# A change to a kernel

A Trainium2 kernel in raw Bass. Each change is traced through the code before it is run; then its result is given, and at the end why.

## The inputs

From the reference program:

~~~python
kernel_name = 'mk_decoder_postln_d1_seqx_r4_9c2466'
~~~

The reference program's inputs, by name, type and shape:

~~~text
x: float32 [4, 512, 512]
ctx_1024: float32 [4, 512, 256]
L0_attn_Wq: float32 [512, 512]
L0_attn_bq: float32 [512]
L0_attn_Wk: float32 [512, 512]
L0_attn_bk: float32 [512]
L0_attn_Wv: float32 [512, 512]
L0_attn_bv: float32 [512]
L0_attn_Wo: float32 [512, 512]
L0_attn_bo: float32 [512]
L0_xattn_Wq: float32 [128, 256]
L0_xattn_bq: float32 [128]
L0_xattn_Wk: float32 [128, 256]
L0_xattn_bk: float32 [128]
L0_ffn_w_gate: float32 [2048, 512]
L0_ffn_w_up: float32 [2048, 512]
L0_ffn_w_down: float32 [512, 2048]
~~~

## The kernel

This version passes the check below. Parts that the changes do not touch are left out, as marked.

~~~python
from contextlib import ExitStack
import numpy as np
import concourse.bass as bass
from concourse import mybir
F32 = mybir.dt.float32
F32R = mybir.dt.float32r
ALU = mybir.AluOpType
ACT = mybir.ActivationFunctionType
AX = mybir.AxisListType
P = 128
B, S, E = 4, 512, 512
H, D = 16, 32
CTX, DK = 256, 128
HID = 2048
ST = S // P
KT = E // P
CT = CTX // P
G = H // 4
TILES = 16
SLOTS = G * TILES
PROBS = 4
HT = HID // P
EPS = 1e-5
# ... lines 24 to 30 stand in the diff
NH = PAIRS * HT
NR = 2
ROTATE, ADD, SPLIT_QK = 1, 3, 5
AV, RECIPS, NORMALIZE, SPLIT_O = 20, 21, 25, 26
# ... lines 35 to 42 stand in the diff
         (("t", 3), 250, (4,), 2), (("a", 3), 252, (4,), 1)]
CHAINS = ("m0:0 c2:3 c3:4 m1:1 AV r15:0 t4:5 t5:6 m2:7 e4:3 e5:4 m3:0 e6:1 e7:2 c4:5 c5:6 t6:7 t7:3 a4:4 a5:0 o12:1 a6:2 a7:5 o13:6 "
          "e8:7 e9:3 o14:4 e10:0 e11:1 m4:2 o15:5 t8:6 t9:7 a8:3 a9:4 m5:0 u0:1 u1:2 c6:5 c7:6 a10:7 a11:3 t10:4 t11:0 m6:1 "
          "u2:2 u3:5 e12:6 e13:7 m7:3 e14:4 e15:0 m8:1 u4:2 u5:5 t12:6 t13:7 t14:3 t15:4 u6:0 a12:1 a13:2 m9:5 u7:6 u8:7 "
          "a14:3 a15:4 m10:0 u9:1 u10:2 u11:5 m11:6 u12:7 u13:2 m12:3 m13:4 m14:0 m15:1")
LENGTHS = {"c": 6, "e": 3, "t": 2, "a": 2, "u": 2, "r": 2, "m": 12, "o": 12}
FIRST_PAIR = ([("X2", n) for n in range(ST)] + [("T", 0), ("T", 1), ("B22", 0), ("T", 2), ("T", 3), ("B22", 1)] +
              [("T", n) for n in range(4, 2 * ST)])
HOPS = {"c": ((1, 2, 3), (1, 4, 8)), "t": ((1, 2), (1, 4)), "a": ((1, 2), (1, 4)), "u": ((1, 2), (1, 4)),
        "e": ((1, 2, 3), (1, 5, 10)), "m": ((1, 2, 3), (1, 9, 15)), "o": ((1, 2, 3, 5), (1, 1, 9, 15)), "r": ((1,), (1,))}
OPERANDS = {"A11": 0, "A12": 1, "A22": 2, "S1": 3, "S2": 4, "S3": 5, "S4": 6}
PRODUCTS = {"p1": ("A11", "B11"), "p2": ("A12", "B21"), "p3": ("S4", "B22"), "p4": ("A22", "T4"),
            "p5": ("S1", "T1"), "p6": ("S2", "T2"), "p7": ("S3", "T3")}
ORDER = ("p1", "p6", "p7", "p2", "p5", "p4", "p3")
SECOND_PAIR = [(name, half) for name in ("B11", "T2", "T3", "B21", "T1", "T4", "B22") for half in range(2)]
TURN = HT - 1
ROOTS = {h: (2 * ST + 2 * (h - 2), 2 * ST + 2 * (h - 2) + 1) for h in range(2, 2 + ST)}
NORMS = {h + 1: tiles for h, tiles in ROOTS.items()}
# ... lines 61 to 69 left out
def pj_bank(key, start):
    return {"q": 0, "k": 1, "r": 1, "b": 1}.get(key[0], start % TILES // 12)
def in_bank(n):
    return 0 < n
def units():
    out = []
    for n in range(GROUPS):
        out.append((("q", n), TILES * n - 29, (3, 3, 3, 3)))
        out.append((("k", n), TILES * n - 24, (4, 4, 4)))
        out.append((("r", n), TILES * n + RECIPS, (4,)))
    out.append((("b", 0), 15, (1, 1, 1, 1)))
    for b in range(B):
        for s in range(ST):
            if b or s < 2:
                out.append((("v", ST * b + s), TILES * G * b - 21 + (0, 4, 16, 20)[s], (3, 3, 3, 3)))
            out.append((("o", ST * b + s), TILES * G * b + (75, 79, 91, 95)[s], (3, 3, 3, 3)))
# ... lines 86 to 112 left out
def turned(n, u, k):
    late = (6 if k < SPLIT_QK else 4) if (n, u) == (1, 1) else 0
    return ENDS["qk"[u], n] + k + late
# ... lines 116 to 120 left out
def program(nc, ctx, d, out):
    def sb(name, shape, dt=F32, on=ctx):
        return on.enter_context(nc.sbuf_tensor(name, shape, dt))
    def sem(name):
        return ctx.enter_context(nc.semaphore(name))
    ident, mhalf, pbias = sb("ident", [P, P]), sb("mhalf", [P, 1]), sb("pbias", [P, 2])
    emax, nemax, esum, erec = (sb(n, [P, KT]) for n in ("emax", "nemax", "esum", "erec"))
    stats2, mv2, veps2, rstd2 = ([sb(f"{n}2", [P, 2 * ST, w])] for n, w in (("stats", 6), ("mv", 2), ("veps", 1), ("rstd", 1)))
    with ExitStack() as first:
        wv_hi, wv_lo = (sb(n, [P, KT, E], F32R, first) for n in ("wv_hi", "wv_lo"))
        x_raw = sb("x_raw", [P, 2, S], F32, first)
        w_hi, w_lo = (sb(n, [P, G, 2, KT, P], F32R, first) for n in ("w_hi", "w_lo"))
        xT_hi, xT_lo = (sb(n, [P, KT, S], F32R, first) for n in ("xT_hi", "xT_lo"))
        vg0 = sb("vg0", [P, ST, E], F32, first)
        cos, sin = sb("cos", [P, S], F32, first), sb("sin", [P, S], F32, first)
        raw, swp = sb("raw", [P, 2, S], F32, first), sb("swp", [P, S], F32, first)
        qk_hi = sb("qk_hi", [P, 2, S], F32R, first)
        ks0, qs0 = sb("ks0", [P, 4, S], F32R, first), sb("qs0", [P, 4, S], F32R, first)
        qs1, ks1 = sb("qs1", [P, 4, S], F32R, first), sb("ks1", [P, 4, S], F32R, first)
        prob, pT = sb("prob", [P, PROBS, S], F32, first), sb("pT", [P, 4, 10 * P], F32, first)
# ... lines 141 to 143 left out
        oT_hi, oT_lo = sb("oT_hi", [P, G, S], F32R, first), sb("oT_lo", [P, G, S], F32R, first)
        o, rb = sb("heads", [P, S], F32, first), sb("rb", [P, ST, 4, D], F32, first)
        mask, bo = sb("mask", [P, S], F32, first), sb("bo", [P, E], F32, first)
        nmax, rsum, rrec = sb("nmax", [P, 2, TILES], F32, first), sb("rsum", [P, 2, ST, 4], F32, first), sb("rrec", [P, TILES], F32, first)
        bcol = sb("bcol", [P, 3 * G], F32, first)
        stats, mv = sb("stats", [P, ST, 6], F32, first), sb("mv", [P, ST, 2], F32, first)
        rstd, veps, nmr = (sb(n, [P, ST], F32, first) for n in ("rstd", "veps", "nmr"))
    vg, qs, ks = [vg0, vg1], [qs0, qs1], [ks0, ks1]
    def cross_set(on, m):
        raw = sb(f"c_raw{m}", [P, CT, S], F32, on)
        with ExitStack() as early:
            hi, lo = sb(f"c_hi{m}", [P, CT, S], F32R, early), sb(f"c_lo{m}", [P, CT, S], F32R, early)
        e = sb(f"e{m}", [P, KT, S], F32, on)
        qk = [sb(f"{n}{m}", [P, 2, S], F32R, on) for n in ("cqk_hi", "cqk_lo")]
        x1T, att = ([sb(f"{n}_{part}{m}", [P, KT, S], F32R, on) for part in ("hi", "lo")] for n in ("x1T", "att"))
        return raw, (hi, lo), e, qk, x1T, att
# ... lines 160 to 165 left out
    t3_next, p1 = sb("t3_next", [P, ST, 2 * P]), sb("p1", [P, S])
    u2, u3, th, half, gated, gated_b = (sb(n, [P, S]) for n in ("u2", "u3", "th", "half", "gated", "gated_b"))
# ... lines 168 to 172 left out
    gates = [[sb(f"g_hi{n}", [P, 4, S], F32R), sb(f"g_lo{n}", [P, 4, S], F32R)] for n in range(2)]
    xb.append(sb("xb3", [P, ST, E]))
    x2T, x3T, t12T, t34T = ([sb(f"{n}_{m}", [P, k, S], F32R) for m in ("hi", "lo")]
# ... lines 176 to 181 left out
    wop_hi, wop_lo = [wop_hi0, wop_hi1], [wop_lo0, wop_lo1]
    wanted = {"B11": (x2T, 0), "B21": (x2T, 2), "B22": (x3T, 0), "T1": (t12T, 0), "T2": (t12T, 2), "T3": (t34T, 0), "T4": (t34T, 2)}
    fresh = {"B11": (xb[2], 0), "B21": (xb[2], 2), "B22": (xb[3], 2), "T1": (tsum[0], 0), "T2": (tsum[1], 0),
             "T3": (t3_next, 0), "T4": (tsum[1], 0)}
    flat = pT[:].rearrange("p h n -> p (h n)")
    stage = {0: flat[:, 0:2 * KT * P], 1: flat[:, 6 * KT * P:8 * KT * P], 2: flat[:, 8 * KT * P:10 * KT * P],
             3: res[:].rearrange("p s e -> p (s e)")[:, 0:2 * KT * P], "v": flat[:, 2 * KT * P:6 * KT * P],
             "o": vg1[:].rearrange("p s e -> p (s e)")}
    pj = ctx.enter_context(nc.psum_tensor("pj", [P, 2, S], F32))
    with ExitStack() as first:
        ps = first.enter_context(nc.psum_tensor("ps", [P, 2, S], F32))
        pa, pb, pc, pv = (first.enter_context(nc.psum_tensor(n, [P, S], F32)) for n in ("pa", "pb", "pc", "pv"))
    pg, pu = ctx.enter_context(nc.psum_tensor("pg", [P, S], F32)), ctx.enter_context(nc.psum_tensor("pu", [P, S], F32))
# ... lines 195 to 201 stand in the diff
    w0_in = [sem(f"w0_in{u}") for u in range(2)]
    w_in = {n: sem(f"w_in_{n}") for n in (1, 2, 3, "v", "o")}
    w_hi_done = {n: sem(f"w_hi_done_{n}") for n in (0, 1, 2, 3, "v", "o")}
    w_lo_done = {n: sem(f"w_lo_done_{n}") for n in (0, 1, 2, 3, "v", "o")}
    x0_in = [sem(f"x0_in{k}") for k in range(KT)]
    x_in = [sem(f"x_in{n}") for n in range(2)]
    xhi_done, xlo_done = sem("xhi_done"), sem("xlo_done")
    pj_full = [sem(f"pj_full{n}") for n in range(8)]
# ... lines 210 to 218 stand in the diff
    rec_done, rb_done, av_done, o_done = (sem(f"{n}_done") for n in ("rec", "rb", "av", "o"))
    r_done = sem("r_done")
    ohi_done, olo_done = sem("ohi_done"), sem("olo_done")
    res_in, res_done = sem("res_in"), sem("res_done")
    z_done, stats_done, mv_done, veps_done, rstd_done, x1_done = (
        sem(f"{n}_done") for n in ("z", "stats", "mv", "veps", "rstd", "x1"))
    x1_stored, nmr_done, spread_done, bo_done = (sem(n) for n in ("x1_stored", "nmr_done", "spread_done", "bo_done"))
    mhalf_done = sem("mhalf_done")
    p_in, p_hi_done, p_lo_done = sem("p_in"), sem("p_hi_done"), sem("p_lo_done")
    c_in, x1_in = [sem(f"c_in{n}") for n in range(2)], [sem(f"x1_in{b}") for b in range(B)]
    chi_done, clo_done = sem("chi_done"), sem("clo_done")
    cqk_moved, cqkhi_done, cqklo_done = (sem(f"cqk{n}") for n in ("_moved", "hi_done", "lo_done"))
    emax_done, nemax_done, e_done, erec_done, att_done = (
        sem(n) for n in ("emax_done", "nemax_done", "e_done", "erec_done", "att_done"))
# ... lines 233 to 250 left out
    def pair_bank(h, name):
        return six[(len(ORDER) * h + ORDER.index(name)) % 6]
    def pair_gated(h, b):
        return [g[:, 2 * (h % 2) + b, :] for g in gates[h // 2 % 2]]
    def pair_down(h):
        return [w[:, h % 2, :] for w in downs[h // 2 % 2]]
    def made(h, name):
        return len(ORDER) * h + ORDER.index(name) + 1
    def twice(h, b):
        return 2 * h + b + 1
    def buffers_free(eng, h):
        if h >= 4:
            eng.wait_ge(part_full, 2 * ST * (h // 2 - 1))
# ... lines 264 to 269 stand in the diff
    def first_pair(n):
        what, s = FIRST_PAIR[n]
        if what == "X2":
            return [v[:, :, s * P:(s + 1) * P] for v in x2T], KT
        if what == "B22":
            return [v[:, :, 2 * s * P:2 * (s + 1) * P] for v in x3T], 2
        return [v[:, :, s // 2 * P:(s // 2 + 1) * P] for v in (t12T, t34T)[s % 2]], KT
    def second_pair(n):
        name, side = SECOND_PAIR[n]
        held, k = wanted[name]
        return [v[:, k:k + 2, 2 * side * P:2 * (side + 1) * P] for v in held]
    def emptied(eng, key):
        kind, n = key
        if kind in "qk" and in_bank(n):
            eng.wait_ge(sin_done, 2 * n + "qk".index(kind) + 1)
            return
        done = {"q": raw_done[0], "k": raw_done[1], "v": v_done, "b": bo_done, "r": r_done, "o": z_done,
                "c": cqk_moved, "e": e_done, "t": t1lo_done, "a": alo_done, "m": z2_done[0], "u": t2lo_done}[kind]
        eng.wait_ge(done, n + 1)
    def o_slot(n):
        return TILES * n + (SPLIT_O if n % G or n < G else SPLIT_O + 10)
    block = ctx.enter_context(nc.Block())
    @block.sync
    def _(sp):
        def load_w(n):
            src = {"v": d["w_v"], "o": d["wo"]}[n] if n in ("v", "o") else d["w_qk"][n * P:(n + 1) * P, :]
            sp.dma_start(stage[n], src).then_inc(w_in[n], 16)
        def load_x(n):
# ... lines 298 to 328 stand in the diff
                sp.wait_ge(xlo_done, B * KT)
                sp.dma_start(p_raw[:], d["w_ctx"]).then_inc(p_in, 16)
# ... lines 331 to 337 stand in the diff
        def features(b):
            sp.wait_ge(x1_stored, 16 * (b + 1))
            if b == 0:
                full(sp, ("k", GROUPS - 1))
            elif b == 1:
# ... lines 343 to 349 stand in the diff
        def weights(h):
            if h == 0:
                full(sp, ("c", 2 * B - 1))
            elif h == 1:
                full(sp, ("a", 3 * KT - 1))
                sp.wait_ge(cqklo_done, 2 * (B - 1))
            else:
                sp.wait_ge(woplo_done, 4 * (h - 1))
                sp.wait_ge(dnlo_done, h - 1)
            j = h % HT
            sp.dma_start(f_raw[h % NR][:], d["w_ffn"][j * P:(j + 1) * P, :]).then_inc(raw_in[h % NR], 16)
# ... lines 361 to 378 stand in the diff
                sp.dma_start(prob[:, k, :], d["xT"][k * P:(k + 1) * P, :]).then_inc(x0_in[k], 16)
        load_w("v")
# ... lines 381 to 403 stand in the diff
                load_x(KT * (b + 1) + LOAD_X.index(at))
            if t >= 0 and b < B and at == 45:
                if b:
                    sp.wait_ge(x1_stored, 16 * b)
                else:
                    sp.wait_ge(w_lo_done[3], 1)
                sp.dma_start(res[:], d["x"][b * P:(b + 1) * P, :]).then_inc(res_in, 16)
            for n in range(B):
                if t == LOAD_X1[n]:
                    features(n)
                if t == LOAD_CONTEXT[n]:
                    context(n)
            for h in range(4):
# ... lines 417 to 441 left out
    def _(pe):
        def products(key):
            kind, n = key
            if kind in "qk":
                u = "qk".index(kind)
                return [(w[:, n % G, u, k, :], x[:, k, :]) for k in range(KT)
# ... lines 448 to 470 left out
            if kind in "ta":
                of = xb[n // ST] if kind == "t" else e_of[n // ST % 2]
                return [(of[:, n % ST, k * P:(k + 1) * P], ident[:]) for k in range(KT)]
            if kind == "u":
                what, s = FIRST_PAIR[n]
                if what == "X2":
                    return [(xb[0][:, s, k * P:(k + 1) * P], ident[:]) for k in range(KT)]
                if what == "B22":
                    return [(xb[1][:, r, k * P:(k + 1) * P], ident[:]) for k in (2, 3) for r in (2 * s, 2 * s + 1)]
                sums = tsum[s // 2 % 2][:].rearrange("p o m -> p (o m)")
                return [(sums[:, (4 * (s % 2) + k) * P:(4 * (s % 2) + k + 1) * P], ident[:]) for k in range(4)]
            return [(rb[:, s, :, :].rearrange("p r d -> p (r d)"), ident[:]) for s in range(ST)]
        def inputs(key, i):
            kind, n = key
            if kind in "qkv":
                of = n // G if kind in "qk" else n // ST
                if i % 3 == 0:
                    pe.wait_ge(xhi_done, KT * of + i // 3 + 1)
                if i % 3 == 2:
                    pe.wait_ge(xlo_done, KT * of + i // 3 + 1)
            if kind in "qk" and i < 2 and n < G:
                pe.wait_ge((w_hi_done, w_lo_done)[i][n], 1 if n else "qk".index(kind) + 1)
            if kind == "v" and i % 3 < 2 and n == 0:
                pe.wait_ge((w_hi_done, w_lo_done)[i % 3]["v"], i // 3 + 1)
            if kind == "o" and i % 3 == 0:
                pe.wait_ge(w_hi_done["o"], i // 3 + 1)
                pe.wait_ge(w_lo_done["o"], i // 3 + 1)
                pe.wait_ge(ohi_done, G * (n // ST) + i // 3 + 1)
# ... lines 499 to 505 stand in the diff
                    pe.wait_ge(w_in["o"], 16)
                if kind == "c":
                    pe.wait_ge(p_lo_done, 1)
                    pe.wait_ge(clo_done, n // 2 + 1)
                if kind == "e":
                    pe.wait_ge(cqkhi_done, 2 * (n // KT) + 2)
                    pe.wait_ge(cqklo_done, 2 * (n // KT) + 2)
                if kind == "t":
                    pe.wait_ge(x1_in[n // ST], 16)
                if kind == "a":
                    pe.wait_ge(att_done, n + 1)
                if kind == "m":
# ... lines 518 to 527 left out
        def unit(key, first, count):
            at, index = PLACE[key]
            pairs = products(key)
            for i in range(first, first + count):
                if i == 0 and index:
                    emptied(pe, BANKS[at][index - 1])
                if i == 0 and at == 2:
                    pe.wait_ge(o_done, min((STARTS[key] - AV) // TILES + 1, GROUPS))
                if i == 0 and at in (3, 4) and index == 0:
                    pe.wait_ge(max_done, SCORES)
                if i == 0 and at in (5, 6, 7) and index == 0:
                    pe.wait_ge((a_moved, b_moved, c_moved)[at - 5], GROUPS * ST)
                inputs(key, i)
                if key[0] in "rtau":
                    mm = pe.transpose(over[at][:, i * P:(i + 1) * P], *pairs[i])
                else:
                    mm = pe.matmul(over[at], *pairs[i], start=i == 0, stop=i == len(pairs) - 1)
            if first + count == len(pairs):
                mm.then_inc(pj_full[at], 1)
# ... lines 547 to 557 stand in the diff
            pe.matmul(ps[:, t % 2, 0:w], qs[n % 2][:, r, s * P:(s + 1) * P], ks[n % 2][:, r, 0:w],
                      start=True, stop=True).then_inc(s_done, 1)
# ... lines 560 to 566 stand in the diff
            for k in range(s + 1):
                dst = (pb, pc, pb, pa)[s]
                c = (k if s else 3) * P
                mm = pe.transpose(dst[:, c:c + P], prob[:, t % PROBS, k * P:(k + 1) * P], ident[:])
            mm.then_inc(t_done, 1)
        def weighted(n):
            for moved in (a_moved, b_moved, c_moved):
                pe.wait_ge(moved, 4 * n + 4)
            pe.wait_ge(v_done, ST * (n // G) + ST)
            if n:
                pe.wait_ge(o_done, n)
            for key in BANKS[2]:
                if 0 < TILES * n + AV - STARTS[key] < TILES:
                    emptied(pe, key)
            for k, s, count, at in WEIGHTED:
                for r in range(4):
                    c = n % G * P + D * r
                    mm = pe.matmul(pv[D * r:D * r + D, s * P:(s + count) * P], vg[n // G % 2][:, k, c:c + D],
                                   pT[:, r, at * P:(at + count) * P], start=(k == 0), stop=(k == s + count - 1),
                                   tile_position=(0, D * r))
            mm.then_inc(av_done, 1)
        def three(dst, n, stationary, moving, first=True, final=True):
            for part, (a, c) in enumerate(((0, 0), (1, 0), (0, 1))):
                for k in range(n):
                    mm = pe.matmul(dst, stationary(k)[a], moving(k)[c], start=(first and part == 0 and k == 0),
                                   stop=(final and part == 2 and k == n - 1))
            return mm
        for t in range(BEGIN, END):
# ... lines 595 to 601 left out
            for n in range(GROUPS):
                if t == (TILES * n + AV if n < GROUPS - 1 else LAST_AV):
# ... lines 604 to 653 left out
        def renewed(n):
# ... lines 655 to 665 left out
            for j in range(4):
                mm = pe.transpose(pd[:, 2 + n % 2, j * P:(j + 1) * P], blocks[j], ident[:])
            mm.then_inc(t2_full, 1)
        def part(c, b, s, dst, first=True, final=True):
            cols = slice(s * P, (s + 1) * P)
            return three(dst, 2, lambda j: [g[:, cols] for g in pair_gated(2 * c + j, b)],
# ... lines 672 to 722 left out
    def _(act):
# ... lines 724 to 729 left out
        def split_x(n):
            k = n % KT
            if n < KT:
                act.wait_ge(x0_in[k], 16)
                act.copy(xT_hi[:, k, :], prob[:, k, :]).then_inc(xhi_done, 1)
            else:
                if k == 0:
                    full(act, ("k", n - 1))
                act.wait_ge(x_in[n % 2], 16 * ((n - KT) // 2 + 1))
                act.copy(xT_hi[:, k, :], x_raw[:, n % 2, :]).then_inc(xhi_done, 1)
        def project(key):
            kind, n = key
            src = over[PLACE[key][0]]
            full(act, key)
            if kind == "v":
# ... lines 745 to 754 stand in the diff
                act.activation(raw[:, u, :], src, ACT.Identity, bias=bcol[:, c:c + 1]).then_inc(raw_done[u], 1)
        def split_qk(n, u):
            act.wait_ge(rot_done, 2 * n + u + 1)
            act.copy(qk_hi[:, u, :], raw[:, u, :]).then_inc(qkhi_done, 1)
        def exp(t):
            n, i, s = t // TILES, t % TILES, ROW[t % ST]
            w = (s + 1) * P
            act.wait_ge(max_done, t + 1)
            act.activation(prob[:, t % PROBS, 0:w], prob[:, t % PROBS, 0:w], ACT.Exp, bias=nmax[:, n % 2, i:i + 1], scale=-1.0,
                           accum_out=rsum[:, n % 2, s, i // ST:i // ST + 1]).then_inc(exp_done, 1)
        def move_a(h):
            if h >= 4:
                act.wait_ge(av_done, h // 4)
# ... lines 768 to 770 left out
        def move_r(n):
            full(act, ("r", n))
# ... lines 773 to 779 left out
        def context_half(b):
# ... lines 781 to 783 left out
            if b >= 2:
                full(act, ("a", KT * (b - 1) - 1))
            act.wait_ge(c_in[b % 2], 16 * (b // 2 + 1))
            act.copy(c_parts[b % 2][0][:].rearrange("p k s -> p (k s)"), c_raw[b % 2][:].rearrange("p k s -> p (k s)")).then_inc(chi_done, 1)
        def context_move(n):
            full(act, ("c", n))
# ... lines 790 to 799 left out
        def t_half(kind, n):
            full(act, (kind, n))
            hi, done = {"t": (x1T[n // ST % 2][0], t1hi_done), "a": (att[n // KT % 2][0], ahi_done)}[kind]
            act.copy(hi[:, :, n % ST * P:(n % ST + 1) * P], over[PLACE[kind, n][0]].rearrange("p (k m) -> p k m", m=P)).then_inc(done, 1)
        def pair_input(n):
            full(act, ("u", n))
# ... lines 806 to 820 left out
        def basic_operands(h):
# ... lines 822 to 825 left out
            if h == 0:
                full(act, ("a", 3 * KT - 1))
            if h == 1:
                full(act, ("m", 3 * ST - 1))
# ... lines 830 to 834 left out
        def pair_rows(h):
            if h < 2:
                full(act, ("a", B * KT - 1))
# ... lines 838 to 897 left out
        for t in range(BEGIN, END):
# ... lines 899 to 902 left out
            for n in range(GROUPS):
                if t == hop(("r", n), 0):
                    move_r(n)
            for key, start, counts, _ in UNITS:
                if key[0] in "qkv" and t == ENDS[key]:
                    project(key)
            for n in range(GROUPS):
                for u in range(2):
                    if t == turned(n, u, SPLIT_QK):
# ... lines 912 to 921 left out
            b, at = t // (TILES * G), t % (TILES * G)
            if t >= 0 and b < B - 1 and at in SPLIT_X:
                split_x(KT * (b + 1) + SPLIT_X.index(at))
# ... lines 925 to 953 left out
    def _(dve):
        def split_w(n):
            dve.wait_ge(w_hi_done[n], 1)
            hi, lo = (w[:, n, :, :, :].rearrange("p a k m -> p (a k m)") for w in (w_hi, w_lo))
            dve.tensor_tensor(lo, stage[n], hi.bitcast(F32), ALU.subtract).then_inc(w_lo_done[n], 1)
# ... lines 959 to 962 left out
        def first_add(u):
            dve.wait_ge(cos_done, u + 1)
            dve.wait_ge(sin_done, u + 1)
            dve.tensor_tensor(raw[:, u, :], raw[:, u, :], swapped(0, u), ALU.add).then_inc(rot_done, 1)
# ... lines 967 to 969 left out
        def swapped(n, u):
            return over[PLACE["qk"[u], n][0]] if n else (pa, pb)[u][:]
        def swap(n, u):
            dve.wait_ge(raw_done[u], n + 1)
            dve.stream_shuffle(swapped(n, u), raw[:, u, :], SWAP).then_inc(swap_done, 1)
        def times_sin(n, u):
            if n:
                dve.wait_ge(rot_done, 2 * n + u)
            dve.wait_ge(swap_done, 2 * n + u + 1)
            dve.tensor_tensor(swp[:] if n else swapped(0, u), swapped(n, u), sin[:], ALU.mult).then_inc(sin_done, 1)
        def row_max(t):
            n, i, s = t // TILES, t % TILES, ROW[t % ST]
            w = (s + 1) * P
            dve.wait_ge(s_done, t + 1)
# ... lines 984 to 990 stand in the diff
        def move_b(h):
            if h >= 4:
                dve.wait_ge(av_done, h // 4)
            dve.wait_ge(t_done, ST * h + 3)
            dve.tensor_copy(pT[:, h % 4, 0:8 * P].rearrange("p (k u m) -> p u k m", u=2, m=P)[:, 0, :, :],
                            pb[:].rearrange("p (k m) -> p k m", m=P)).then_inc(b_moved, 1)
        def move_c(h):
            dve.wait_ge(t_done, ST * h + 4)
            dve.tensor_copy(pT[:, h % 4, 8 * P:10 * P], pc[:, 0:2 * P]).then_inc(c_moved, 1)
        def spread_bias():
            dve.wait_ge(const_in, 48)
            dve.tensor_copy(rb[:].rearrange("p g r d -> p g (r d)"),
# ... lines 1003 to 1009 stand in the diff
            dve.reciprocal(rrec[:], rsum[:, n % 2, :, :].rearrange("p s r -> p (s r)")).then_inc(rec_done, 1)
            dve.wait_ge(rec_done, n + 1)
            dve.tensor_copy(rb[:], rrec[:].rearrange("p (s r) -> p s r", r=4).unsqueeze(3)
                            .to_broadcast([P, ST, 4, D])).then_inc(rb_done, 1)
        def normalize(n):
            dve.wait_ge(av_done, n + 1)
            dve.wait_ge(r_done, n + 1)
            dve.tensor_tensor(o[:], pv[:], o[:], ALU.mult).then_inc(o_done, 1)
        def summed(n):
            if n % ST == 0:
                dve.wait_ge(res_done, n + ST)
            full(dve, ("o", n))
# ... lines 1022 to 1028 left out
        def energy_max(n):
            i = n % KT
            full(dve, ("e", n))
# ... lines 1032 to 1042 left out
        def t_half(kind, n):
            (hi, lo), hi_done, done = {"t": (x1T[n // ST % 2], t1hi_done, t1lo_done), "a": (att[n // KT % 2], ahi_done, alo_done)}[kind]
            cols = slice(n % ST * P, (n % ST + 1) * P)
            dve.wait_ge(hi_done, n + 1)
            dve.tensor_tensor(lo[:, :, cols], over[PLACE[kind, n][0]].rearrange("p (k m) -> p k m", m=P),
                              hi[:, :, cols].bitcast(F32), ALU.subtract).then_inc(done, 1)
        def pair_input(n):
            (hi, lo), k = first_pair(n)
# ... lines 1051 to 1053 left out
            dve.tensor_tensor(lo, over[PLACE["u", n][0]].rearrange("p (k m) -> p k m", k=k), hi.bitcast(F32),
                              ALU.subtract).then_inc(t2lo_done, 1)
        def renewed(n):
            hi, lo = second_pair(n)
            dve.wait_ge(t2hi_done, len(FIRST_PAIR) + n + 1)
            dve.tensor_tensor(lo, pd[:, 2 + n % 2, :].rearrange("p (k m) -> p k m", k=2), hi.bitcast(F32),
                              ALU.subtract).then_inc(t2lo_done, 1)
        def mixed(n):
            tile = xb[n // ST][:, n % ST, :]
            full(dve, ("m", n))
# ... lines 1064 to 1082 left out
        def pair_rows(h):
            dve.wait_ge(dnhi_done, h + 1)
            hi, lo = pair_down(h)
            dve.tensor_tensor(lo, f_raw[h % NR][:, 2 * KT * P:], hi.bitcast(F32), ALU.subtract).then_inc(dnlo_done, 1)
# ... lines 1087 to 1099 left out
        def pair_rest(h):
            dve.wait_ge(ghi_done, twice(h, 1))
            hi, lo = pair_gated(h, 1)
            dve.tensor_tensor(lo, gated_b[:], hi.bitcast(F32), ALU.subtract).then_inc(glo_b_done, 1)
        def pair_step(h):
# ... lines 1105 to 1138 left out
            dve.scalar_tensor_tensor(half[:], th[:], 1.0, pair_bank(h, "p2"), ALU.add, ALU.mult).then_inc(gate_read, 1)
# ... lines 1140 to 1155 left out
            dve.scalar_tensor_tensor(gated[:], half[:], 0.5, pair_bank(h, "p4"), ALU.mult, ALU.mult).then_inc(gated_done, 1)
# ... lines 1157 to 1172 left out
            dve.scalar_tensor_tensor(half[:], th[:], 1.0, pair_bank(h, "p3"), ALU.add, ALU.mult).then_inc(gate_read, 1)
# ... lines 1174 to 1177 left out
            dve.scalar_tensor_tensor(gated_b[:], half[:], 0.5, pair_bank(h, "p5"), ALU.mult, ALU.mult).then_inc(gated_done, 1)
# ... lines 1179 to 1193 left out
        for t in range(BEGIN, END):
# ... lines 1195 to 1200 left out
            if t >= AV and (t - AV) % TILES == 0 and (t - AV) // TILES < GROUPS:
                recips((t - AV) // TILES)
            for n in range(GROUPS):
                for u in range(2):
                    if n and t == turned(n, u, ROTATE):
                        swap(n, u)
                    if n and t == turned(n, u, ROTATE + 1):
# ... lines 1208 to 1215 left out
            for n in range(GROUPS):
                if t == (TILES * n + NORMALIZE if n < GROUPS - 1 else hop(("r", n), 0) + 3):
# ... lines 1218 to 1255 left out
    def _(pool):
        def times_cos(n, u):
            pool.wait_ge(swap_done, 2 * n + u + 1)
            pool.tensor_tensor(raw[:, u, :], raw[:, u, :], cos[:], ALU.mult).then_inc(cos_done, 1)
        def add(n, u):
            pool.wait_ge(cos_done, 2 * n + u + 1)
            pool.wait_ge(sin_done, 2 * n + u + 1)
            pool.tensor_tensor(raw[:, u, :], raw[:, u, :], swp[:], ALU.add).then_inc(rot_done, 1)
        def split_qk(n, u):
            pool.wait_ge(qkhi_done, 2 * n + u + 1)
            pool.tensor_tensor(raw[:, u, :].bitcast(F32R), raw[:, u, :], qk_hi[:, u, :].bitcast(F32),
                               ALU.subtract).then_inc(qklo_done, 1)
        def split_o(n):
            g = n % G
            pool.wait_ge(o_done, n + 1)
            if n >= G and g == 0:
                full(pool, ("o", ST * (n // G) - 1))
# ... lines 1273 to 1279 left out
        def split_w(n, k):
# ... lines 1281 to 1284 left out
            else:
                hi, lo = (w[:, n, :, :, :].rearrange("p a k m -> p (a k m)") for w in (w_hi, w_lo))
                pool.tensor_tensor(lo, stage[n], hi.bitcast(F32), ALU.subtract).then_inc(w_lo_done[n], 1)
        def residual(b):
# ... lines 1289 to 1291 left out
            for s in range(ST):
                pool.tensor_tensor(res[:, s, :], res[:, s, :], bo[:], ALU.add).then_inc(res_done, 1)
# ... lines 1294 to 1301 left out
        def context_rest(b):
# ... lines 1303 to 1306 left out
            if b == 1:
                pool.wait_ge(s_done, TILES * (GROUPS - 1))
            pool.wait_ge(chi_done, b + 1)
            hi, lo = c_parts[b % 2]
            pool.tensor_tensor(lo[:].rearrange("p k s -> p (k s)"), c_raw[b % 2][:].rearrange("p k s -> p (k s)"),
                               hi[:].rearrange("p k s -> p (k s)").bitcast(F32), ALU.subtract).then_inc(clo_done, 1)
        def context_query(n):
            hi, lo = cqk[n // 2 % 2]
            pool.wait_ge(cqkhi_done, n + 1)
            pool.tensor_tensor(lo[:, n % 2, :], c_raw[n // 2 % 2][:, n % 2, :], hi[:, n % 2, :].bitcast(F32),
# ... lines 1317 to 1339 left out
        def sums(s):
# ... lines 1341 to 1344 left out
            if s >= 2:
                full(pool, ("u", FIRST_PAIR.index(("T", 2 * (s - 2) + 1))))
# ... lines 1347 to 1352 left out
        def next_sums(k):
# ... lines 1354 to 1357 left out
            for s in range(ST):
# ... lines 1359 to 1362 left out
                dst, a, c = ((tsum[0][:, s, :], low3, low2), (t3_next[:, s, :], high3, low3),
                             (tsum[1][:, s, :], high3, tsum[0][:, s, :]), (tsum[1][:, s, :], tsum[1][:, s, :], high2))[k]
                pool.tensor_tensor(dst, a, c, ALU.subtract).then_inc(tnext_done, 1)
        def weight_sums(h):
# ... lines 1367 to 1372 left out
            else:
                full(pool, ("e", B * KT - 1))
# ... lines 1375 to 1380 left out
        def operands(h):
            raw_w = f_raw[h % NR]
            hi, lo = wop_hi[h % 2][:].bitcast(F32), wop_lo[h % 2]
            pool.wait_ge(wophi_done, 3 * h + 1)
            if h >= 2:
                pool.wait_ge(product_done, made(h - 2, "p3"))
            pool.tensor_tensor(lo[:, 0:2, :], raw_w[:, 0:4 * P].rearrange("p (o m) -> p o m", o=2), hi[:, 0:2, :],
                               ALU.subtract).then_inc(woplo_done, 1)
            pool.wait_ge(wophi_done, 3 * h + 2)
            pool.tensor_tensor(lo[:, 2, :], raw_w[:, 6 * P:8 * P], hi[:, 2, :], ALU.subtract).then_inc(woplo_done, 1)
            pool.wait_ge(wophi_done, 3 * h + 3)
            for k in (0, 2):
                pool.tensor_tensor(lo[:, 3 + k:5 + k, :], wsum[:, k:k + 2, :], hi[:, 3 + k:5 + k, :],
                                   ALU.subtract).then_inc(woplo_done, 1)
        def pair_rest(h, b):
            pool.wait_ge(ghi_done, twice(h, b))
# ... lines 1397 to 1402 stand in the diff
            for n in range(B * ST):
                if t == hop(("o", n), 2):
                    root1(n)
            for n in range(GROUPS):
                for u in range(2):
                    if t == turned(n, u, ROTATE):
                        times_cos(n, u)
                    if n and t == turned(n, u, ADD):
                        add(n, u)
                    if t == turned(n, u, SPLIT_QK) + (n == 0):
                        split_qk(n, u)
                if t == (o_slot(n) if n < GROUPS - 1 else hop(("r", n), 0) + 7):
                    split_o(n)
            b, at = t // (TILES * G), t % (TILES * G)
            if t >= 0 and b < B - 1 and at in SPLIT_X:
                split_x(KT * (b + 1) + SPLIT_X.index(at))
# ... lines 1419 to 1453 left out
                    root(n)
            if TURN - 3 <= h < TURN:
                next_sums(h - TURN + 3)
            if h in (HT + 2, HT + 3):
                for s in range(ST):
                    last_root(ST * (h - HT - 2) + s)
        pair_rest(NH - 1, 1)
        for n in range(2 * ST):
            last_root(2 * ST + n)
def layouts(a):
    def tiles(w):
        return w.reshape(-1, P, w.shape[1]).transpose(1, 0, 2)
    pos = np.arange(S, dtype=np.float32)
# ... lines 1467 to 1485 stand in the diff
        "cT": a["ctx_1024"].reshape(B, S, CT, P).transpose(0, 3, 2, 1).reshape(B * P, CT * S),
        "w_ctx": np.stack([tiles(a[f"L0_xattn_W{n}"].T) for n in "qk"]).transpose(1, 0, 2, 3).reshape(P, 2 * CT * DK),
        "bctx": np.stack([a["L0_xattn_bq"], a["L0_xattn_bk"]]).T,
        "w_ffn": np.concatenate(
            [w.reshape(HT, P, KT, P).transpose(0, 3, 2, 1).reshape(HT, P, KT * P)
             for w in (a["L0_ffn_w_gate"], a["L0_ffn_w_up"])] +
            [a["L0_ffn_w_down"].T.reshape(HT, P, E)], axis=2).reshape(HT * P, 2 * KT * P + E),
    }
def kernel(**inputs):
    import concourse.bacc as bacc
    from concourse.bass_utils import run_bass_kernel_spmd
    nc = bacc.Bacc("TRN2", target_bir_lowering=False, num_devices=1)
    arrays, d = {}, {}
    for name, a in layouts({k: np.asarray(v) for k, v in inputs.items()}).items():
        a = np.ascontiguousarray(a)
        arrays[f"in_{name}"] = a
        d[name] = nc.dram_tensor(f"in_{name}", a.shape, F32, kind="ExternalInput").ap()
    out = nc.dram_tensor("out", (B * P, ST * E), F32, kind="ExternalOutput").ap()
    decoder_layer(nc, d, out)
    got = run_bass_kernel_spmd(nc, [arrays], core_ids=[0]).results[0]["out"]
    return got.reshape(B, P, ST, E).transpose(0, 2, 1, 3).reshape(B, S, E)
~~~

## The check

Each version is built for the chip and then run in the instruction-level simulator with its race detector on. The run must end, and the outputs must be finite and agree with the reference within bounds. A version can fail by a data race, a semaphore race, a deadlock, NaN or inf, wrong values, a read of memory that it has not written, or a refusal by the build. The simulator fills memory that was never written with NaN and refuses most reads of bytes that still belong to an earlier tile.

## Change 1, to the kernel above

~~~diff
--- before.py
+++ after.py
@@ -24,7 +24,7 @@
 MASKED = -1e30
 LAG = 3
 ROW = (3, 2, 0, 1)
-SWAP = [i ^ 1 for i in range(32)]
+SWAP = [i ^ 4 for i in range(32)]
 GROUPS = B * G
 SCORES = GROUPS * TILES
 PAIRS = B // 2
@@ -35,8 +35,8 @@
 BEGIN = -29
 SPLIT_W = {(1, 0): (-22, -20), (2, 0): (-11, -11), (3, 0): (17, 17)}
 SPLIT_LATE = {("o", 0): 18, ("o", 1): 20, ("o", 2): 22, ("o", 3): 24}
-LOAD_X = (10, 11, 30, 32)
-SPLIT_X = (29, 31, 34, 36)
+LOAD_X = (10, 11, 30, 31)
+SPLIT_X = (29, 30, 33, 35)
 CROSS = [(("c", 0), 224, (6,), 0), (("c", 1), 228, (6,), 0), (("t", 0), 232, (4,), 1), (("e", 0), 234, (3,), 0),
          (("t", 1), 235, (4,), 2), (("e", 1), 236, (3,), 1), (("e", 2), 239, (3,), 0), (("t", 2), 239, (4,), 2),
          (("e", 3), 241, (3,), 1), (("a", 0), 243, (4,), 0), (("a", 1), 247, (4,), 0), (("a", 2), 248, (4,), 1),
@@ -195,7 +195,6 @@
     pd = ctx.enter_context(nc.psum_tensor("pd", [P, ST, E], F32))
     over = [pj[:, 0, :], pj[:, 1, :], pv[:], ps[:, 0, :], ps[:, 1, :], pa[:], pb[:], pc[:]]
     six = [pg[:], pu[:], pj[:, 0, :], pj[:, 1, :], pd[:, 0, :], pd[:, 1, :]]
-    scratch = nc.dram_tensor("qk_scratch", (GROUPS * 4 * P, S), F32, kind="Internal").ap()
     x1_dram = nc.dram_tensor("x1_scratch", (B * P, ST * E), F32, kind="Internal").ap()
     WEIGHTED = [(0, 0, 1, 6), (0, 1, 1, 8), (1, 1, 1, 9), (0, 2, 2, 0), (1, 2, 2, 2), (2, 2, 2, 4), (3, 3, 1, 7)]
     const_in, late_in = sem("const_in"), sem("late_in")
@@ -210,9 +209,9 @@
     raw_done = [sem(f"raw_done{u}") for u in range(2)]
     swap_done, sin_done, cos_done, rot_done = (sem(f"{n}_done") for n in ("swap", "sin", "cos", "rot"))
     qkhi_done, qklo_done = sem("qkhi_done"), sem("qklo_done")
-    stored = [sem(f"stored{u}") for u in range(2)]
-    stacked = [sem(f"stacked{u}") for u in range(2)]
-    first_q, first_k = [sem(f"first_q{r}") for r in range(2)], [sem(f"first_k{r}") for r in range(4)]
+    q_stacked, k_stacked = ([sem(f"{u}_stacked{n}") for n in range(2)] for u in "qk")
+    bo_in, mask_done = sem("bo_in"), sem("mask_done")
+    first_q, first_k = [sem(f"first_q{r}") for r in range(2)], [sem(f"first_k{r}") for r in range(3)]
     v_done = sem("v_done")
     s_done, max_done, exp_done, t_done = (sem(f"{n}_done") for n in ("s", "max", "exp", "t"))
     a_moved, b_moved, c_moved = (sem(f"{n}_moved") for n in "abc")
@@ -264,6 +263,12 @@
     def tail_bank(n):
         return (pair_bank(NH - 1, "p2"), pair_bank(NH - 1, "p4"), pair_bank(NH - 1, "p3"), pair_bank(NH - 1, "p5"),
                 pd[:, 2, :], pd[:, 3, :], pair_bank(NH - 1, "p6"), pair_bank(NH - 1, "p7"))[n]
+    def sources_free(eng, u, n):
+        if n == 1:
+            for loaded in (first_q, first_k)[u]:
+                eng.wait_ge(loaded, 64)
+        else:
+            eng.wait_ge((q_stacked, k_stacked)[u][(n - 1) % 2], 64 * (n // 2))
     def full(eng, key):
         at, index = PLACE[key]
         eng.wait_ge(pj_full[at], index + 1)
@@ -298,31 +303,29 @@
             if n >= KT + 2:
                 sp.wait_ge(xlo_done, n - 1)
             sp.dma_start(x_raw[:, n % 2, :], d["xT"][n * P:(n + 1) * P, :]).then_inc(x_in[n % 2], 16)
-        def store(n, u, lo):
-            rows = (4 * n + 2 * lo + u) * P
-            if n == 0:
-                sp.wait_ge((qkhi_done, qklo_done)[lo], u + 1)
+        def half(u, lo):
+            return raw[:, u, :] if lo else qk_hi[:, u, :].bitcast(F32)
+        def first_head(u, lo):
+            sp.wait_ge((qkhi_done, qklo_done)[lo], u + 1)
+            for j in range(4):
+                if lo == (j // 2 if u == 0 else j % 2):
+                    sp.dma_start((qs0, ks0)[u][D * j:D * j + D, 0, :].bitcast(F32),
+                                 raw[0:P:4, u, :] if lo else qk_hi[0:P:4, u, :].bitcast(F32)).then_inc((first_q, first_k)[u][0], 16)
+        def first_stack():
+            for j in range(4):
+                sp.dma_start(qs0[D * j:D * j + D, 1, :].bitcast(F32), qk_hi[1:P:4, 0, :].bitcast(F32)).then_inc(first_q[1], 16)
+            for r, count in ((1, 1), (2, 2)):
+                for j in range(4):
+                    sp.dma_start(ks0[D * j:D * j + D, r, :].bitcast(F32), qk_hi[r:P:4, 1, :].bitcast(F32)).then_inc(first_k[r], 16)
+        def stack(n, u):
+            if n >= 2 and u == 0:
+                sp.wait_ge(s_done, TILES * (n - 1))
+            for lo in range(2):
+                sp.wait_ge((qkhi_done, qklo_done)[lo], 2 * n + u + 1)
                 for j in range(4):
                     if lo == (j // 2 if u == 0 else j % 2):
-                        head = raw[0:D, u, :] if lo else qk_hi[0:D, u, :].bitcast(F32)
-                        sp.dma_start((qs0, ks0)[u][D * j:D * j + D, 0, :].bitcast(F32), head).then_inc((first_q, first_k)[u][0], 16)
-            if lo:
-                sp.wait_ge(qklo_done, 2 * n + u + 1)
-                sp.dma_start(scratch[rows:rows + P, :], raw[:, u, :]).then_inc(stored[u], 16)
-            else:
-                sp.wait_ge(qkhi_done, 2 * n + u + 1)
-                sp.dma_start(scratch[rows:rows + P, :], qk_hi[:, u, :].bitcast(F32)).then_inc(stored[u], 16)
-        def stack(n):
-            if n >= 2:
-                sp.wait_ge(s_done, TILES * (n - 1))
-            for u in range(2):
-                sp.wait_ge(stored[u], 32 * (n + 1))
-                for j in range(4):
-                    lo = j // 2 if u == 0 else j % 2
-                    rows = (4 * n + 2 * lo + u) * P
-                    dst = (qs, ks)[u]
-                    sp.dma_start(dst[n % 2][D * j:D * j + D, :, :].bitcast(F32),
-                                 scratch[rows:rows + P, :].rearrange("(r d) s -> d r s", d=D)).then_inc(stacked[n % 2], 16)
+                        sp.dma_start((qs, ks)[u][n % 2][D * j:D * j + D, :, :].bitcast(F32),
+                                     half(u, lo)).then_inc((q_stacked, k_stacked)[u][n % 2], 16)
         def context(b):
             if b == 0:
                 full(sp, ("v", B * ST - 1))
@@ -331,7 +334,7 @@
                 sp.dma_start(pbias[:], d["bctx"]).then_inc(p_in, 16)
             elif b == 1:
                 for u in range(2):
-                    sp.wait_ge(stored[u], 32 * GROUPS)
+                    sources_free(sp, u, GROUPS)
             else:
                 sp.wait_ge(cqklo_done, 2 * (b - 1))
             sp.dma_start(c_raw[b % 2][:], d["cT"][b * P:(b + 1) * P, :]).then_inc(c_in[b % 2], 16)
@@ -343,7 +346,7 @@
                 sp.wait_ge(av_done, GROUPS - G)
             elif b == 2:
                 for u in range(2):
-                    sp.wait_ge(stored[u], 32 * GROUPS)
+                    sources_free(sp, u, GROUPS)
             else:
                 sp.wait_ge(av_done, GROUPS)
             sp.dma_start(xb[b][:], x1_dram[b * P:(b + 1) * P, :]).then_inc(x1_in[b], 16)
@@ -361,18 +364,6 @@
         def finished_rows(b):
             sp.wait_ge(tile_done, ST * (b + 1))
             sp.dma_start(out[b * P:(b + 1) * P, :], xb[b][:]).then_inc(out_done, 16)
-        def first_stack():
-            for u in range(2):
-                sp.wait_ge(stored[u], 32)
-                for r in range(1, 2 if u == 0 else 4):
-                    for j in range(4):
-                        rows = (2 * (j // 2 if u == 0 else j % 2) + u) * P
-                        if u == 0:
-                            sp.dma_start(qs0[D * j:D * j + D, 1:4, :].bitcast(F32),
-                                         scratch[rows + D:rows + P, :].rearrange("(r d) s -> d r s", d=D)).then_inc(first_q[1], 16)
-                        else:
-                            sp.dma_start(ks0[D * j:D * j + D, r, :].bitcast(F32),
-                                         scratch[rows + D * r:rows + D * r + D, :]).then_inc(first_k[r], 16)
         for u in range(2):
             sp.dma_start(stage[0][:, u * KT * P:(u + 1) * KT * P], d["w_qk"][0:P, u * KT * P:(u + 1) * KT * P]).then_inc(w0_in[u], 16)
             for k in (2 * u, 2 * u + 1):
@@ -381,23 +372,23 @@
         for dst, name in ((bcol, "bcol"), (cos, "cos"), (sin, "sin")):
             sp.dma_start(dst[:], d[name]).then_inc(const_in, 16)
         load_w(1)
-        for dst, name in ((ident, "ident"), (mask, "mask"), (bo, "bo")):
-            sp.dma_start(dst[:], d[name]).then_inc(late_in, 16)
+        sp.dma_start(ident[:], d["ident"]).then_inc(late_in, 16)
+        sp.dma_start(mask[:, S - P:S], d["mask"]).then_inc(late_in, 16)
         load_w(2)
         for t in range(BEGIN, END):
             for n in range(GROUPS):
                 for u in range(2):
-                    if t == turned(n, u, SPLIT_QK):
-                        store(n, u, 0)
-                    if t == turned(n, u, SPLIT_QK + 1):
-                        store(n, u, 1)
-                if t == TILES * n - (11 if n == 1 else 13):
-                    if n:
-                        stack(n)
-                    else:
-                        first_stack()
+                    if n == 0 and t == turned(n, u, SPLIT_QK):
+                        first_head(u, 0)
+                    if n == 0 and t == turned(n, u, SPLIT_QK + 1):
+                        first_head(u, 1)
+                    if t == (turned(n, u, SPLIT_QK + 1) if n == 1 else TILES * n - 16) and n:
+                        stack(n, u)
+                if n == 0 and t == -13:
+                    first_stack()
             if t == 5:
                 load_w("o")
+                sp.dma_start(bo[:], d["bo"]).then_inc(bo_in, 16)
                 load_w(3)
             b, at = t // (TILES * G), t % (TILES * G)
             if t >= 0 and b < B - 1 and at in LOAD_X:
@@ -499,7 +490,7 @@
                 pe.wait_ge(olo_done, G * (n // ST) + i // 3 + 1)
             if kind == "r":
                 pe.wait_ge(rb_done, n + 1)
-                pe.wait_ge(late_in, 48)
+                pe.wait_ge(late_in, 32)
             if i == 0:
                 if kind == "b":
                     pe.wait_ge(spread_done, 1)
@@ -547,11 +538,13 @@
         def scores(t):
             n, r, s = t // TILES, t % TILES // ST, ROW[t % ST]
             if t % TILES == 0 and n:
-                pe.wait_ge(stacked[n % 2], 128 * ((n + 1) // 2))
+                pe.wait_ge(q_stacked[n % 2], 64 * ((n + 1) // 2))
+                pe.wait_ge(k_stacked[n % 2], 64 * ((n + 1) // 2))
             if n == 0 and t % ST == 0:
                 if r < 2:
                     pe.wait_ge(first_q[r], 64)
-                pe.wait_ge(first_k[r], 64)
+                if r < 3:
+                    pe.wait_ge(first_k[r], 64)
             if t >= 2:
                 pe.wait_ge(max_done, t - 1)
             w = max(2, s + 1) * P
@@ -560,7 +553,7 @@
         def transposes(t):
             h, s = t // ST, ROW[t % ST]
             if t == 0:
-                pe.wait_ge(late_in, 48)
+                pe.wait_ge(late_in, 32)
             pe.wait_ge(exp_done, t + 1)
             if h and s:
                 pe.wait_ge((c_moved, b_moved, a_moved)[s - 1], h)
@@ -745,10 +738,8 @@
                 act.copy(vg[n // ST % 2][:, n % ST, :], src).then_inc(v_done, 1)
             else:
                 u = "qk".index(kind)
-                if n == 1:
-                    act.wait_ge((first_q, first_k)[u][0], 64)
                 if n:
-                    act.wait_ge(stored[u], 32 * n)
+                    sources_free(act, u, n)
                 else:
                     act.wait_ge(const_in, 48)
                 c = 3 * (n % G) + u
@@ -984,7 +975,8 @@
             if t >= PROBS:
                 dve.wait_ge(t_done, t + 1 - PROBS)
             elif t == 0:
-                dve.wait_ge(late_in, 48)
+                dve.wait_ge(late_in, 32)
+                dve.wait_ge(mask_done, 1)
                 dve.wait_ge(xlo_done, KT)
             dve.tensor_tensor_reduce(prob[:, t % PROBS, 0:w], ps[:, t % 2, 0:w], mask[:, S - w:S], -D ** -0.5, 3e38,
                                      ALU.add, ALU.min, accum_out=nmax[:, n % 2, i:i + 1]).then_inc(max_done, 1)
@@ -1003,7 +995,7 @@
                             bcol[:].rearrange("p (g n) -> p g n", n=3)[:, :, 2:3].to_broadcast([P, G, P])).then_inc(spread_done, 1)
         def add_bias():
             full(dve, ("b", 0))
-            dve.wait_ge(late_in, 48)
+            dve.wait_ge(bo_in, 16)
             dve.tensor_tensor(bo[:], over[PLACE["b", 0][0]], bo[:], ALU.add).then_inc(bo_done, 1)
         def recips(n):
             dve.wait_ge(exp_done, TILES * (n + 1))
@@ -1397,6 +1389,7 @@
             hi, lo = pair_gated(h, b)
             pool.tensor_tensor(lo, (gated, gated_b)[b][:], hi.bitcast(F32), ALU.subtract).then_inc((glo_done, glo_b_done)[b], 1)
         pool.memset(mhalf[:], -0.5).then_inc(mhalf_done, 1)
+        pool.memset(mask[:, 0:S - P], 0.0).then_inc(mask_done, 1)
         pool.wait_ge(mhalf_done, 1)
         pool.wait_ge(const_in, 48)
         for t in range(BEGIN, END):
@@ -1467,19 +1460,20 @@
     theta = np.power(np.float32(10000.0), -np.arange(0, D, 2, dtype=np.float32) / D)
     def halves(w):
         return w.reshape(P, KT, G, P)
-    angle = pos[None, :] * np.tile(np.repeat(theta, 2), 4)[:, None]
-    sign = np.tile(np.array([-1.0, 1.0], np.float32), P // 2)[:, None]
-    mask = np.zeros((P, S), np.float32)
-    mask[:, S - P:] = np.triu(np.full((P, P), MASKED, np.float32), 1)
+    def by_dim(w):
+        return w.reshape(*w.shape[:-1], 4, D).swapaxes(-1, -2).reshape(w.shape)
+    angle = pos[None, :] * np.repeat(theta, 8)[:, None]
+    sign = np.tile(np.repeat(np.array([-1.0, 1.0], np.float32), 4), D // 2)[:, None]
+    mask = np.triu(np.full((P, P), MASKED, np.float32), 1)
     x = a["x"]
-    qk = np.stack([halves(tiles(a[f"L0_attn_W{n}"])) for n in "qk"])
+    qk = np.stack([by_dim(halves(tiles(a[f"L0_attn_W{n}"]))) for n in "qk"])
     return {
         "xT": x.reshape(B, S, KT, P).transpose(0, 2, 3, 1).reshape(B * KT * P, S),
         "x": x.reshape(B, ST, P, E).transpose(0, 2, 1, 3).reshape(B * P, ST * E),
         "w_qk": qk.transpose(3, 1, 0, 2, 4).reshape(G * P, 2 * KT * P),
         "w_v": tiles(a["L0_attn_Wv"]).reshape(P, KT * E),
         "wo": tiles(a["L0_attn_Wo"]).reshape(P, KT * E),
-        "bcol": np.stack([a[f"L0_attn_b{n}"].reshape(G, P) for n in "qkv"]).transpose(2, 1, 0).reshape(P, 3 * G),
+        "bcol": np.stack([by_dim(a[f"L0_attn_b{n}"].reshape(G, P)) if n in "qk" else a[f"L0_attn_b{n}"].reshape(G, P) for n in "qkv"]).transpose(2, 1, 0).reshape(P, 3 * G),
         "bo": np.broadcast_to(a["L0_attn_bo"], (P, E)),
         "cos": np.cos(angle), "sin": np.sin(angle) * sign,
         "mask": mask, "ident": np.eye(P, dtype=np.float32),
~~~

### Trace

**1. The diff, hunk by hunk.**
- `SWAP` becomes `i ^ 4`, the shuffle partner used on `raw`.
- `LOAD_X` and `SPLIT_X` move a slot earlier in places, touching `x_raw`.
- The DRAM `scratch` goes.
- Semaphores `stored` and `stacked` go. `q_stacked`, `k_stacked`, `bo_in` and `mask_done` arrive, and `first_k` shrinks from four to three.
- `sources_free` is new.
- `store` and the old `stack` become `half`, `first_head`, `first_stack` and `stack`, SBUF to SBUF, into `qs` and `ks`.
- `context` and `features` wait with `sources_free`, and the old `first_stack` is removed.
- Constant loads: `mask` is loaded in its last 128 columns only, and `bo` moves to t=5.
- The slot loop calls the new functions.
- PE waits: `late_in` 32, and the stacked semaphores.
- ACT `project` waits change, DVE waits change, and Pool gains a memset of `mask`.
- The host layout gains `by_dim`, a new angle and sign, and a [P, P] mask.

**2. Host layout against SWAP.** `by_dim` reshapes the last axis to (4, 32) and swaps, so head r, dimension d sits at partition 4d+r. The rotary partner d^1 is therefore p^4, inside a block of 32, which is `SWAP`. `np.repeat(theta, 8)` gives 16·8=128 rows, eight per pair of dimensions. The sign is four rows of -1, then four of +1, tiled 16 times. `bcol` uses the same order for q and k and leaves v alone. These agree.

**3. Constants.** `late_in` now has two increments, `ident` and `mask`, so 32 is the full count. The DMA fills `mask[:, S - P:S]` and Pool's memset fills `mask[:, 0:S - P]`; these columns are disjoint. `row_max` waits for both at t=0. `bo` has its own `bo_in`, and `add_bias` waits for 16. No wait at 48 on `late_in` remains in the printed lines.

**4. Stacked counts.** `stack(n, u)` issues four DMAs in total, two per half, so 64 each. For n=1, slot 1 reaches 64; n=2, slot 0 reaches 64; n=3, slot 1 reaches 128; n=15, slot 1 reaches 512. `scores` asks 64·((n+1)//2): 64, 64, 128, 512. `sources_free(.., 16)` asks slot 1 for 64·8=512. Each count is the full sum of its slot. A slot's next group is issued only after `s_done` at TILES·(n-1), whose scores waited for the previous sum, so increments of two groups do not mix.

**5. Is `raw` or `qk_hi` overwritten while a DMA reads it?** `project` for n=1 waits 64 on both `first_q` semaphores or all three `first_k`; for larger n it waits on the previous group's stack. `split_qk` follows `rot_done`, which follows that new `raw`. So the sources are held until the reads land.

**6. Shapes of the new `stack`.** The destination is [32, 4, 512] and the source [128, 512]. Both have 65,536 elements, ordered d, r, s on one side and 4d+r, s on the other, so element order agrees. Each side takes its partitions from its leading dimension, the form the Trainium skill's DMA page requires. Loads such as `res[:]` from `d["x"]` already join different ranks. The slice `0:P:4` also steps partitions in the leading dimension only.

**7. Group 0, head 0.** `first_head(0, 0)` writes j=0,1 of `qs0[.., 0, :]` from `qk_hi[0:P:4]`, and lo=1 writes j=2,3 from `raw`. For u=1, lo=0 writes j=0,2 and lo=1 writes j=1,3. Each semaphore reaches 64. So the four 32-row blocks hold q as hi, hi, lo, lo and k as hi, lo, hi, lo, giving all four products.

**8. Group 0, heads 1 to 3: does `first_stack` cover them?** For q its only write is `qs0[D * j:D * j + D, 1, :]` from `qk_hi[1:P:4, 0, :]`, for j=0..3. The removed code wrote `1:4`. For k, `(r, count)` runs over (1,1) and (2,2), and the write is `ks0[D * j:D * j + D, r, :]`; `count` is never used. So rows written are q: 0 and 1; k: 0, 1 and 2. Rows `qs0[:, 2]`, `qs0[:, 3]` and `ks0[:, 3]` get nothing here.

**9. Does another instruction write them first?** The slot loop calls `stack(n, u)` only where `and n` holds, so n=0 is excluded. The next user of slot 0 is n=2, which waits `s_done` at 16, after group 0's scores. `qs0` and `ks0` are allocated fresh in `first`, with no printed earlier view of their bytes. No writer is found.

**10. The read.** `scores(8)` has n=0, r=8//4=2, s=ROW[0]=3. Its waits are `if r < 2` for `first_q`, skipped, and `first_k[2]` at 64, which is met by four DMAs. It then issues a matmul on `qs[0][:, 2, 384:512]` and `ks[0][:, 2, 0:512]`. The stationary operand was never written. Nothing blocks it: max and exp for t=0..7 proceed normally. At t=12 both operands, row 3 of each, are unwritten.

**11. Head 1 as well.** At t=4 to 7 the row 1 blocks all come from `qk_hi`, with no `raw` half. The contraction gives 4·hi·hi in place of (hi+lo)·(hi+lo), about four times the score. That is finite but wrong, and would show only in the final comparison, later than t=8.

**12. Remaining places.** `load_x(7)` at slot 31 waits `xlo_done` 6, produced by the split at slot 30, which needs only the load at 11. SP therefore waits briefly and no cycle forms. Local `half` in the SP body hides the tensor of that name only there, and SP does not use the tensor. `context(1)` and `features(2)` wait for all stacks, counted in step 4.

**13. Weighing.** The unwritten read at t=8 occurs on every schedule and precedes any output comparison. The memory holds the simulator's NaN fill, so a NaN report is the close alternative, but the fault itself is reading rows of `qs0` no instruction wrote. Wrong scores for head 1 rank behind it. The forecast is a failure by a read of unwritten memory.

Verdict before the run: it reads memory that it has not written, or goes out of bounds (chance of passing: 3 in 100).

### Result

The version read memory that it had not written, or went out of bounds.

~~~text
RuntimeError: Attempt to read data for sbuf tensor qs0 (id: 31) accessed memory that's uninitialized
~~~

## Trying a fix

Steps 8 to 10 found this fault. The message's tensor `qs0` (id 31) is first read unwritten by `scores(8)` at row 2, since `first_stack` writes row 1 only. The repair must supply `qs0` rows 2 and 3 and `ks0` row 3, and also the missing `raw` halves of step 11 and of `ks0` row 2, with semaphore counts to match.

~~~diff
--- before.py
+++ after.py
@@ -264,8 +264,9 @@
         return (pair_bank(NH - 1, "p2"), pair_bank(NH - 1, "p4"), pair_bank(NH - 1, "p3"), pair_bank(NH - 1, "p5"),
                 pd[:, 2, :], pd[:, 3, :], pair_bank(NH - 1, "p6"), pair_bank(NH - 1, "p7"))[n]
+    first_counts = ((64, 192), (64, 64, 128))
     def sources_free(eng, u, n):
         if n == 1:
-            for loaded in (first_q, first_k)[u]:
-                eng.wait_ge(loaded, 64)
+            for loaded, count in zip((first_q, first_k)[u], first_counts[u]):
+                eng.wait_ge(loaded, count)
         else:
             eng.wait_ge((q_stacked, k_stacked)[u][(n - 1) % 2], 64 * (n // 2))
@@ -313,9 +314,11 @@
                                  raw[0:P:4, u, :] if lo else qk_hi[0:P:4, u, :].bitcast(F32)).then_inc((first_q, first_k)[u][0], 16)
         def first_stack():
-            for j in range(4):
-                sp.dma_start(qs0[D * j:D * j + D, 1, :].bitcast(F32), qk_hi[1:P:4, 0, :].bitcast(F32)).then_inc(first_q[1], 16)
-            for r, count in ((1, 1), (2, 2)):
-                for j in range(4):
-                    sp.dma_start(ks0[D * j:D * j + D, r, :].bitcast(F32), qk_hi[r:P:4, 1, :].bitcast(F32)).then_inc(first_k[r], 16)
+            for r in range(1, 4):
+                for u in range(2):
+                    for j in range(4):
+                        lo = j // 2 if u == 0 else j % 2
+                        sp.dma_start((qs0, ks0)[u][D * j:D * j + D, r, :].bitcast(F32),
+                                     raw[r:P:4, u, :] if lo else qk_hi[r:P:4, u, :].bitcast(F32)).then_inc(
+                                         (first_q[1], first_k[min(r, 2)])[u], 16)
         def stack(n, u):
             if n >= 2 and u == 0:
@@ -543,7 +546,7 @@
             if n == 0 and t % ST == 0:
                 if r < 2:
-                    pe.wait_ge(first_q[r], 64)
+                    pe.wait_ge(first_q[r], first_counts[0][r])
                 if r < 3:
-                    pe.wait_ge(first_k[r], 64)
+                    pe.wait_ge(first_k[r], first_counts[1][r])
             if t >= 2:
                 pe.wait_ge(max_done, t - 1)
~~~

Each row 1 to 3 now gets four blocks per operand, high or low as in `stack`. Twelve DMAs bring `first_q[1]` to 192; four and eight bring `first_k[1]` and `first_k[2]` to 64 and 128. PE and `sources_free` wait for those full counts, so sources stay held. Every source steps partitions in its leading dimension. No memory or semaphore is added. The remaining risk is a fault in the later stacks or in the moved loads, hidden until now. Chance of passing: 85 in 100.

The patched version passed the check.

The run confirms that the rows are filled and the counts hold; the patched version was not run on a chip. The patch cures the fault and keeps the direct copies. `first_q[1]` at 192 holds head 1 until q rows 2 and 3 have landed too, as the kernel before the change did, where each DMA on `first_q[1]` wrote rows `1:4`. No run tested the `raw` halves alone. `first_stack` has no wait of its own: it relies on those in `first_head`, whose slots likely come earlier, by left-out lines.

## Why change 1 failed

The rule that decides the case comes from the message and the check: SBUF must be written before a matmul reads it. Before the change, the removed `first_stack` protected these rows with `1:4` for q and `range(1, 2 if u == 0 else 4)` for k. The message gives no slot; t=8 is likely, as the first such read.

A chip would be harmed: the code gives those scores whatever bytes the unwritten rows held (not run).

The trace in hindsight. Step 8 decided it, with 9 and 10. Step 12 is false in "which needs only the load at 11", if it is meant of the count: `xlo_done` at 6 counts tiles 0 to 5, so the load at 10 and the `full(act, ("k", n - 1))` wait before tile 4 count too; Pool's `split_x` is left out. Step 9's claim of no other writer rested partly on left-out lines; the message confirms it for `qs0` and says nothing of `ks0`. Step 11's second fault, `qk_hi` used for all four j in head 1, is absent from the patched version, where `lo` picks the block by j. Whether step 11's values would fail the comparison is not run.

To carry over. When a staging path through DRAM is replaced by direct copies, list for the special first group every destination row each loop writes, check that loop variables such as `count` are used, and compare with every row the matmuls read.
